# A change to a kernel

A Trainium2 kernel in Tile for eight cores. Each change is traced through the code before it is run; then its result is given, and at the end why.

## The inputs

From the reference program:

~~~python
kernel_name = 'mk_conv_preact_d2_conv_nchw256_49dd4a'
~~~

The reference program's inputs, by name, type and shape, before any split over the cores:

~~~text
x: bfloat16 [8, 256, 56, 56]
L0_conv_weight: bfloat16 [256, 2304]
L1_conv_qkv_w: bfloat16 [768, 256]
L1_conv_proj_w: bfloat16 [256, 512]
L1_conv_bn_gamma: bfloat16 [256]
L1_conv_bn_beta: bfloat16 [256]
L1_conv_bn_mean: bfloat16 [256]
L1_conv_bn_var: bfloat16 [256]
~~~

## The kernel

This version passes the check below. Lines that stand in the diff are not repeated here, as marked.

~~~python
import numpy as np
import ml_dtypes
from concourse import mybir, bass
from concourse.libnrt import PhysicalAddress, logical_to_physical_core_id
import concourse.replica_groups as rg
BF = mybir.dt.bfloat16
F32 = mybir.dt.float32
A = mybir.AluOpType
AF = mybir.ActivationFunctionType
ET = mybir.EngineType
NCORE = 8
TOK = 3136
H = 56
NW = 196
def input_shard_spec():
    return {"x": (("core_a", "core_b", "hbm"), None, None, None)}
def _consts():
    p = np.arange(128)
    win, i, j = p // 16, (p // 4) % 4, p % 4
    same = win[:, None] == win[None, :]
    near = (abs(i[:, None] - i[None, :]) <= 2) & (abs(j[:, None] - j[None, :]) <= 2)
    ident = np.eye(128)
    pool = (same & near) * 0.04
    h4 = (p % 32) // 8
    hm = (h4[:, None] == (np.arange(32) // 8)[None, :]) * 1.0
    h16 = p // 8
    e = np.zeros((128, 2, 32))
    for gg in range(2):
        e[p, gg, gg * 16 + h16] = 1.0
    sel = np.zeros((128, 2, 2, 2, 128))
    for s in range(2):
# ... lines 32 to 42 stand in the diff
    V, S, G, T = nc.vector, nc.scalar, nc.gpsimd, nc.tensor
    PSUM = bass.MemoryType.PSUM
# ... lines 45 to 66 stand in the diff
        Pm = cb[:, 128:256]
# ... lines 68 to 135 stand in the diff
                        for oh in range(2):
# ... lines 137 to 156 stand in the diff
                    pc = ps.tile([128, 448], F32, name="pc", tag="s")
                    n = 0
                    for kh in range(2):
                        for tp in range(9):
                            dy, dx = tp // 3, tp % 3
                            T.matmul(
                                pc[:].rearrange("p (h w) -> p h w", w=H),
                                lhsT=convT[:, kh, tp, oh * 128:(oh + 1) * 128],
                                rhs=xp[:, kh, 8 * k + dy:8 * k + dy + 8, dx + 1:dx + 57],
                                start=n == 0, stop=n == 17,
                            )
                            n += 1
                    dst = x1w[:, oh, k * 448:(k + 1) * 448].rearrange("p (s w i j) -> p s i w j", s=2, w=14, i=4)
                    for s in range(2):
                        V.tensor_tensor(
                            dst[:, s],
                            pc[:, s * 224:(s + 1) * 224].rearrange("p (i w j) -> p i w j", i=4, j=4),
                            xs[:, oh, k * 448 + s * 224:k * 448 + (s + 1) * 224].rearrange("p (i w j) -> p i w j", i=4, j=4),
# ... lines 175 to 353 stand in the diff
~~~

## The check

Each version is built for the chip and then run in the instruction-level simulator with its race detector on. The run must end, and the outputs must be finite and agree with the reference within bounds. A version can fail by a data race, a semaphore race, a deadlock, NaN or inf, wrong values, a read of memory that it has not written, or a refusal by the build. The simulator fills memory that was never written with NaN and refuses most reads of bytes that still belong to an earlier tile. Tile gives a tile its slot at its first write; tiles of one tag take their slots in the order in which the code first writes them, while other ready work may be reordered; a deadlock over slots is found when the kernel is built.

## Change 1, to the kernel above

~~~diff
--- before.py
+++ after.py
@@ -32,11 +32,11 @@
         for gg in range(2):
             for hf in range(2):
                 sel[32 * (2 * s + hf) + 16 * gg + h16, s, gg, hf, p] = 1.0
-    bf = np.concatenate([ident, pool, hm, e.reshape(128, -1), sel.reshape(128, -1)], 1)
+    ind = (win[:, None] == np.arange(8)[None, :]) * 1.0
+    bf = np.concatenate([ident, pool, hm, e.reshape(128, -1), sel.reshape(128, -1), ind], 1)
     gmat = (p[:, None] // 8 == p[None, :] // 8) / 8.0
-    par = np.stack([(win % 2 == 0), (win % 2 == 1)], 1) * 1.0
     eps = np.tile(np.array([1e-5, 1e-15]), (128, 1))
-    f32 = np.concatenate([gmat, par, eps], 1)
+    f32 = np.concatenate([gmat, eps], 1)
     return bf.astype(ml_dtypes.bfloat16), f32.astype(np.float32)
 def kernel(tc, ins, outs):
     nc = tc.nc
@@ -45,22 +45,21 @@
     cb_np, cf_np = _consts()
     cb_d = nc.inline_tensor(cb_np, name="cb")
     cf_d = nc.inline_tensor(cf_np, name="cf")
-    out_v = outs[0].rearrange("b (t p) h w -> b p t (h w)", p=128)
+    out_v = outs[0].rearrange("b (t p) h w -> p b t (h w)", p=128)
     vfix = float(0.04 / np.float32(ml_dtypes.bfloat16(0.04)))
-    chunks = [(512 * k, min(512, TOK - 512 * k)) for k in range(7)]
+    CH = 256
+    chunks = [(t, min(CH, TOK - t)) for t in range(0, TOK, CH)]
+    nch = len(chunks)
     done = [(t + n) // 224 for t, n in chunks]
-    groups = [(0 if k == 0 else done[k - 1], done[k]) for k in range(7)]
-    with (
-        tc.tile_pool(name="const", bufs=1) as cp,
-        tc.tile_pool(name="ps", bufs=4, space=PSUM) as ps,
-        tc.tile_pool(name="ps4", bufs=1, space=PSUM) as ps4,
-    ):
-        rcv = [
-            [cp.tile([128, 2, (b - a) * 224], BF, name=f"rcv{r}_{k}") for k, (a, b) in enumerate(groups)]
-            for r in range(1, NCORE)
-        ]
+    send_at = [1, 3, 5, 7, 9, 11, 12]
+    groups, prev = [], 0
+    for k in send_at:
+        groups.append((prev, done[k]))
+        prev = done[k]
+    with tc.tile_pool(name="const", bufs=1) as cp:
+        rcv = [cp.tile([128, 7, 2, (b - a) * 224], BF, name=f"rcv{k}") for k, (a, b) in enumerate(groups)]
         osb = [cp.tile([128, 2, (b - a) * 224], BF, name=f"osb{k}") for k, (a, b) in enumerate(groups)]
-        shared = [t[:] for row in rcv for t in row]
+        shared = [t[:] for t in rcv]
         cb = cp.tile([128, cb_np.shape[1]], BF, name="cbt")
         cf = cp.tile([128, cf_np.shape[1]], F32, name="cft")
         ident, IP = cb[:, 0:128], cb[:, 0:256]
@@ -68,68 +67,94 @@
         hm = cb[:, 256:288]
         Em = cb[:, 288:352].rearrange("p (g m) -> p g m", g=2)
         Sel = cb[:, 352:1376].rearrange("p (s g h m) -> p s g h m", s=2, g=2, h=2)
-        gmat, par = cf[:, 0:128], cf[:, 128:130]
-        eps_gn, eps_den = cf[:, 130:131], cf[:, 131:132]
-        convT = cp.tile([128, 2, 9, 256], BF, name="convT")
+        ind = cb[:, 1376:1384]
+        gmat = cf[:, 0:128]
+        eps_gn, eps_den = cf[:, 128:129], cf[:, 129:130]
         qkvT = cp.tile([128, 2, 768], BF, name="qkvT")
         projT = cp.tile([128, 4, 256], BF, name="projT")
         bias = cp.tile([128, 2], F32, name="bias")
         x1w = cp.tile([128, 2, TOK], BF, name="x1w")
-        x1n = cp.tile([128, 2, TOK], BF, name="x1n")
-        def group_norm_coeffs(stats, nst, pool, nm):
-            mv = pool.tile([128, 2], F32, name=f"mv{nm}")
-            V.bn_aggr(mv[:], stats)
-            me = pool.tile([128, 2], F32, name=f"me{nm}")
-            V.tensor_copy(me[:, 0:1], mv[:, 0:1])
-            V.scalar_tensor_tensor(me[:, 1:2], mv[:, 0:1], mv[:, 0:1], mv[:, 1:2], op0=A.mult, op1=A.add)
-            pg = ps.tile([128, 512], F32, name="pg", tag="s")
-            T.matmul(pg[:, 0:2], lhsT=gmat, rhs=me[:], start=True, stop=True)
-            gm = pool.tile([128, 2], F32, name=f"gm{nm}")
-            V.tensor_copy(gm[:], pg[:, 0:2])
-            nv = pool.tile([128, 1], F32, name=f"nv{nm}")
-            V.scalar_tensor_tensor(nv[:], gm[:, 0:1], gm[:, 0:1], gm[:, 1:2], op0=A.mult, op1=A.subtract)
-            lv = pool.tile([128, 1], F32, name=f"lv{nm}")
-            S.activation(lv[:], nv[:], AF.Ln, bias=eps_gn, scale=-1.0)
-            rn = pool.tile([128, 2], F32, name=f"rn{nm}")
-            S.activation(rn[:, 0:1], lv[:], AF.Exp, scale=-0.5)
-            V.scalar_tensor_tensor(rn[:, 1:2], gm[:, 0:1], -1.0, rn[:, 0:1], op0=A.mult, op1=A.mult)
-            return rn
-        with tc.tile_pool(name="p1", bufs=1) as p1:
+        vbd = [cp.tile([128, 2, 4, 512], BF, name=f"vbd{i}") for i in range(2)]
+        qbd = [cp.tile([128, 4, 4, CH], BF, name=f"qbd{i}") for i in range(2)]
+        with tc.tile_pool(name="p1", bufs=1) as p1, tc.tile_pool(name="ps", bufs=8, space=PSUM) as ps:
             xs = p1.tile([128, 2, TOK], BF, name="xs")
             xp = p1.tile([128, 2, 58, 60], BF, name="xp")
             wsb = p1.tile([128, 2, 2304], BF, name="wsb")
             qsb = p1.tile([128, 6, 256], BF, name="qsb")
             pw = p1.tile([128, 2, 512], BF, name="pw")
             bn = p1.tile([128, 4, 2], BF, name="bn")
+            convT = p1.tile([128, 2, 9, 256], BF, name="convT")
+            junk = p1.tile([128, 1], F32, name="junk")
             xv = ins["x"][0].rearrange("(t p) h w -> p t (h w)", p=128)
+            wv = ins["L0_conv_weight"].rearrange("(t p) f -> p t f", p=128)
+            HX = 1792
+            nc.sync.dma_start(out=xs[:, 0, 0:HX], in_=xv[:, 0, 0:HX])
             nc.scalar.dma_start(out=cf[:], in_=cf_d[:, :])
-            nc.scalar.dma_start(out=cb[:], in_=cb_d[:, :])
-            wv = ins["L0_conv_weight"].rearrange("(t p) f -> p t f", p=128)
-            for t in range(2):
-                nc.sync.dma_start(out=wsb[:, t], in_=wv[:, t])
-            for t in range(2):
-                nc.sync.dma_start(out=xs[:, t, 0:1792], in_=xv[:, t, 0:1792])
-                nc.sync.dma_start(out=xs[:, t, 1792:], in_=xv[:, t, 1792:])
+            nc.sync.dma_start(out=xs[:, 1, 0:HX], in_=xv[:, 1, 0:HX])
+            nc.scalar.dma_start(out=cb[:, 0:128], in_=cb_d[:, 0:128])
+            nc.sync.dma_start(out=xs[:, 0, HX:], in_=xv[:, 0, HX:])
+            nc.sync.dma_start(out=xs[:, 1, HX:], in_=xv[:, 1, HX:])
+            for kh in range(2):
+                nc.sync.dma_start(out=wsb[:, :, kh * 1152:(kh + 1) * 1152], in_=wv[:, :, kh * 1152:(kh + 1) * 1152])
+            nc.sync.dma_start(out=cb[:, 128:], in_=cb_d[:, 128:])
             qv = ins["L1_conv_qkv_w"].rearrange("(g h t d) c -> t g h d c", g=2, h=16, t=3)
             for t in range(3):
                 for g in range(2):
-                    nc.scalar.dma_start(out=qsb[:, t * 2 + g, :], in_=qv[t, g])
-            nc.scalar.dma_start(out=pw[:], in_=ins["L1_conv_proj_w"].rearrange("(t p) f -> p t f", p=128))
+                    nc.sync.dma_start(out=qsb[:, t * 2 + g, :], in_=qv[t, g])
+            nc.sync.dma_start(out=pw[:], in_=ins["L1_conv_proj_w"].rearrange("(t p) f -> p t f", p=128))
             for q, nm in enumerate(["gamma", "beta", "mean", "var"]):
-                nc.scalar.dma_start(out=bn[:, q, :], in_=ins[f"L1_conv_bn_{nm}"].rearrange("(t p) -> p t", p=128))
+                nc.sync.dma_start(out=bn[:, q, :], in_=ins[f"L1_conv_bn_{nm}"].rearrange("(t p) -> p t", p=128))
             for t in range(2):
                 G.memset(xp[:, t, 0, :], 0.0)
                 G.memset(xp[:, t, 57, :], 0.0)
                 G.memset(xp[:, t, 1:57, 0:2], 0.0)
                 G.memset(xp[:, t, 1:57, 58:60], 0.0)
+            for t in vbd + qbd:
+                G.memset(t[:].rearrange("p a b c -> p (a b c)"), 0.0)
+            def coeffs(me, nm):
+                pg = ps.tile([128, 512], F32, name="pg", tag="s")
+                T.matmul(pg[:, 0:2], lhsT=gmat, rhs=me, start=True, stop=True)
+                gm = cp.tile([128, 2], F32, name=f"gm{nm}")
+                V.tensor_copy(gm[:], pg[:, 0:2])
+                nv = cp.tile([128, 1], F32, name=f"nv{nm}")
+                V.scalar_tensor_tensor(nv[:], gm[:, 0:1], gm[:, 0:1], gm[:, 1:2], op0=A.mult, op1=A.subtract)
+                lv = cp.tile([128, 1], F32, name=f"lv{nm}")
+                S.activation(lv[:], nv[:], AF.Ln, bias=eps_gn, scale=-1.0)
+                rn = cp.tile([128, 2], F32, name=f"rn{nm}")
+                S.activation(rn[:, 0:1], lv[:], AF.Exp, scale=-0.5)
+                V.scalar_tensor_tensor(rn[:, 1:2], gm[:, 0:1], -1.0, rn[:, 0:1], op0=A.mult, op1=A.mult)
+                return rn
+            def aggregate(stats, nm):
+                mv = cp.tile([128, 2], F32, name=f"mv{nm}")
+                V.bn_aggr(mv[:], stats)
+                me = cp.tile([128, 2], F32, name=f"me{nm}")
+                V.tensor_copy(me[:, 0:1], mv[:, 0:1])
+                V.scalar_tensor_tensor(me[:, 1:2], mv[:, 0:1], mv[:, 0:1], mv[:, 1:2], op0=A.mult, op1=A.add)
+                return me
+            S.activation(junk[:], eps_gn, AF.Ln, bias=eps_gn)
+            st1 = p1.tile([128, 2, 7, 6], F32, name="st1")
+            sq = p1.tile([128, 2], F32, name="sq")
+            scr = p1.tile([128, HX], BF, name="scr")
+            S.activation(scr[:], xs[:, 1, 0:HX], AF.Copy, accum_out=sq[:, 0:1])
+            S.activation(scr[:], xs[:, 1, 0:HX], AF.Square, accum_out=sq[:, 1:2])
+            for k in range(7):
+                V.bn_stats(st1[:, 0, k], xs[:, 0, k * 448:(k + 1) * 448])
+            me0 = aggregate(st1[:, 0], "a0")
+            rn1 = [coeffs(me0[:], "a0")]
+            for k in range(4, 7):
+                V.bn_stats(st1[:, 1, k], xs[:, 1, k * 448:(k + 1) * 448])
+            me1 = aggregate(st1[:, 1, 4:7], "a1")
+            V.tensor_scalar(me1[:], me1[:], 3.0 / 7.0, None, op0=A.mult)
+            V.scalar_tensor_tensor(me1[:], sq[:], 1.0 / TOK, me1[:], op0=A.mult, op1=A.add)
+            rn1.append(coeffs(me1[:], "a1"))
             evac = [0]
             def copy_out(dst, src):
                 evac[0] += 1
                 if evac[0] % 2:
+                    S.activation(dst, src, AF.Copy)
+                else:
                     V.tensor_copy(dst, src)
-                else:
-                    S.activation(dst, src, AF.Copy)
-            for kh in range(2):
+            def conv_weights(kh):
                 for tp in range(0, 9, 3):
                     pt = ps.tile([128, 3, 2, 128], BF, name="pt", tag="s")
                     for dt_ in range(3):
@@ -137,20 +162,48 @@
                             wt = wsb[:, oh].rearrange("p (c k) -> p k c", k=9)[:, tp + dt_, kh * 128:(kh + 1) * 128]
                             T.transpose(pt[:, dt_, oh], wt, ident)
                     copy_out(convT[:, kh, tp:tp + 3, :].rearrange("p k o -> p (k o)"), pt[:].rearrange("p k t o -> p (k t o)"))
-            st1 = p1.tile([128, 2, 7, 6], F32, name="st1")
-            rn1 = []
-            for t in range(2):
-                for k in range(7):
-                    V.bn_stats(st1[:, t, k], xs[:, t, k * 448:(k + 1) * 448])
-                rn1.append(group_norm_coeffs(st1[:, t], 7, p1, f"a{t}"))
-            for k in range(7):
+            def normalise(t, r0, r1):
+                dst = xp[:, t, 1 + r0:1 + r1, 2:58]
+                src = xs[:, t, r0 * 56:r1 * 56].rearrange("p (h w) -> p h w", w=H)
+                if t == 0:
+                    V.tensor_scalar(dst, src, rn1[t][:, 0:1], rn1[t][:, 1:2], op0=A.mult, op1=A.add)
+                else:
+                    S.activation(dst, src, AF.Identity, bias=rn1[t][:, 1:2], scale=rn1[t][:, 0:1])
+            normalise(0, 0, 9)
+            conv_weights(0)
+            normalise(1, 0, 9)
+            conv_weights(1)
+            for a in range(9, 56, 8):
                 for t in range(2):
-                    dst = xp[:, t, 1 + 8 * k:9 + 8 * k, 2:58]
-                    src = xs[:, t, k * 448:(k + 1) * 448].rearrange("p (h w) -> p h w", w=H)
-                    if t == 0:
-                        V.tensor_scalar(dst, src, rn1[t][:, 0:1], rn1[t][:, 1:2], op0=A.mult, op1=A.add)
-                    else:
-                        S.activation(dst, src, AF.Identity, bias=rn1[t][:, 1:2], scale=rn1[t][:, 0:1])
+                    normalise(t, a, min(a + 8, 56))
+            def qkv_proj_weights():
+                bnf = p1.tile([128, 4, 2], F32, name="bnf")
+                V.tensor_copy(bnf[:], bn[:])
+                lb = p1.tile([128, 2], F32, name="lb")
+                S.activation(lb[:], bnf[:, 3, :], AF.Ln, bias=eps_gn)
+                inv = p1.tile([128, 2], F32, name="inv")
+                S.activation(inv[:], lb[:], AF.Exp, scale=-0.5)
+                V.tensor_tensor(inv[:], inv[:], bnf[:, 0, :], op=A.mult)
+                mi = p1.tile([128, 2], F32, name="mi")
+                V.tensor_tensor(mi[:], bnf[:, 2, :], inv[:], op=A.mult)
+                V.tensor_tensor(bias[:], bnf[:, 1, :], mi[:], op=A.subtract)
+                pws = p1.tile([128, 2, 4, 4, 32], BF, name="pws")
+                for t in range(2):
+                    V.tensor_scalar(
+                        pws[:, t].rearrange("p c g m -> p g c m"),
+                        pw[:, t].rearrange("p (g c m) -> p g c m", g=4, c=4),
+                        inv[:, t:t + 1], None, op0=A.mult,
+                    )
+                pt = ps.tile([128, 4, 2, 128], BF, name="ptp", tag="s")
+                for c in range(4):
+                    for oh in range(2):
+                        T.transpose(pt[:, c, oh], pws[:, oh, c].rearrange("p g m -> p (g m)"), ident)
+                copy_out(projT[:].rearrange("p c o -> p (c o)"), pt[:].rearrange("p c t o -> p (c t o)"))
+                for kh in range(2):
+                    pt = ps.tile([128, 6, 128], BF, name="ptq", tag="s")
+                    for q in range(6):
+                        T.transpose(pt[:, q], qsb[:, q, kh * 128:(kh + 1) * 128], ident)
+                    copy_out(qkvT[:, kh], pt[:].rearrange("p q o -> p (q o)"))
             st2 = p1.tile([128, 2, 7, 6], F32, name="st2")
             for k in range(7):
                 for oh in range(2):
@@ -175,179 +228,216 @@
                             op=A.add,
                         )
                     V.bn_stats(st2[:, oh, k], x1w[:, oh, k * 448:(k + 1) * 448])
-            bnf = p1.tile([128, 4, 2], F32, name="bnf")
-            V.tensor_copy(bnf[:], bn[:])
-            lb = p1.tile([128, 2], F32, name="lb")
-            S.activation(lb[:], bnf[:, 3, :], AF.Ln, bias=eps_gn)
-            inv = p1.tile([128, 2], F32, name="inv")
-            S.activation(inv[:], lb[:], AF.Exp, scale=-0.5)
-            V.tensor_tensor(inv[:], inv[:], bnf[:, 0, :], op=A.mult)
-            mi = p1.tile([128, 2], F32, name="mi")
-            V.tensor_tensor(mi[:], bnf[:, 2, :], inv[:], op=A.mult)
-            V.tensor_tensor(bias[:], bnf[:, 1, :], mi[:], op=A.subtract)
-            pws = p1.tile([128, 2, 4, 4, 32], BF, name="pws")
-            for t in range(2):
-                V.tensor_scalar(
-                    pws[:, t].rearrange("p c g m -> p g c m"),
-                    pw[:, t].rearrange("p (g c m) -> p g c m", g=4, c=4),
-                    inv[:, t:t + 1], None, op0=A.mult,
-                )
-            pt = ps.tile([128, 4, 2, 128], BF, name="ptp", tag="s")
-            for c in range(4):
-                for oh in range(2):
-                    src = pws[:, oh, c].rearrange("p g m -> p (g m)")
-                    T.transpose(pt[:, c, oh], src, ident)
-            copy_out(projT[:].rearrange("p c o -> p (c o)"), pt[:].rearrange("p c t o -> p (c t o)"))
-            for kh in range(2):
-                pt = ps.tile([128, 6, 128], BF, name="ptq", tag="s")
-                for q in range(6):
-                    T.transpose(pt[:, q], qsb[:, q, kh * 128:(kh + 1) * 128], ident)
-                copy_out(qkvT[:, kh], pt[:].rearrange("p q o -> p (q o)"))
-            rn2 = [group_norm_coeffs(st2[:, t], 7, cp, f"b{t}") for t in range(2)]
-            for a, b in ((0, 512), (512, 1536), (1536, TOK)):
-                for t in range(2):
-                    V.tensor_scalar(x1n[:, t, a:b], x1w[:, t, a:b], rn2[t][:, 0:1], rn2[t][:, 1:2], op0=A.mult, op1=A.add)
-            for t in range(2):
-                V.tensor_scalar(x1w[:, t], x1w[:, t], bias[:, t:t + 1], None, op0=A.add)
+                if k == 2:
+                    qkv_proj_weights()
+            rn2 = [coeffs(aggregate(st2[:, t], f"b{t}")[:], f"b{t}") for t in range(2)]
         with (
             tc.tile_pool(name="p2", bufs=2) as p2,
-            tc.collective(replica_groups=[list(range(NCORE))], shared_outs=shared, sems=7) as cc,
+            tc.tile_pool(name="pbig", bufs=3, space=PSUM) as pb,
+            tc.tile_pool(name="psml", bufs=2, space=PSUM) as ps,
+            tc.collective(replica_groups=[list(range(NCORE))], shared_outs=shared, sems=len(groups)) as cc,
         ):
-            v33 = [p2.tile([128, 2, 8, 33], BF, name=f"v33_{i}", bufs=1) for i in range(3)]
-            for t in v33:
-                G.memset(t[:, :, :, 32:33], 1.0)
-            blk = 0
-            for ck, (c0, cn) in enumerate(chunks):
-                qT = p2.tile([128, 2, 2, 512], BF, name="qT")
-                qz = p2.tile([128, 2, 2, 512], BF, name="qz")
-                qn = p2.tile([128, 2, 2, 512], BF, name="qn")
-                kvs = []
-                for b0 in range(0, cn, 128):
-                    bn_ = min(128, cn - b0)
-                    nw = bn_ // 16
-                    nr = bn_ // 32
-                    t0 = c0 + b0
-                    vv = v33[blk % 3]
-                    blk += 1
-                    pqk = ps.tile([128, 512], F32, name="pqk", tag="s")
-                    pv = ps.tile([128, 512], F32, name="pv", tag="s")
+            def big(nm):
+                return pb.tile([128, 1024], F32, name=nm, tag="b")
+            def small(nm):
+                return ps.tile([128, 512], F32, name=nm, tag="s")
+            st = [dict() for _ in chunks]
+            def blocks(i):
+                return [(b, min(128, chunks[i][1] - 128 * b)) for b in range((chunks[i][1] + 127) // 128)]
+            def norm(i):
+                t0, n = chunks[i]
+                xn = st[i]["xn"] = p2.tile([128, 2, CH], BF, name="xn")
+                for t in range(2):
+                    V.tensor_scalar(xn[:, t, 0:n], x1w[:, t, t0:t0 + n], rn2[t][:, 0:1], rn2[t][:, 1:2], op0=A.mult, op1=A.add)
+                for t in range(2):
+                    V.tensor_scalar(x1w[:, t, t0:t0 + n], x1w[:, t, t0:t0 + n], bias[:, t:t + 1], None, op0=A.add)
+            def qkv(i):
+                xn = st[i]["xn"]
+                raw = st[i]["raw"] = p2.tile([128, 2, 1024], BF, name="raw")
+                for b, m in blocks(i):
+                    pq = big("pqkv")
                     for kh in range(2):
-                        T.matmul(pqk[0:bn_], lhsT=x1n[:, kh, t0:t0 + bn_], rhs=qkvT[:, kh, 0:512], start=kh == 0, stop=kh == 1)
-                        T.matmul(pv[0:bn_, 0:256], lhsT=x1n[:, kh, t0:t0 + bn_], rhs=qkvT[:, kh, 512:768], start=kh == 0, stop=kh == 1)
-                    raw = p2.tile([128, 768], BF, name="raw")
-                    S.activation(raw[0:bn_, 0:512], pqk[0:bn_], AF.Copy)
-                    V.tensor_copy(vv[0:bn_, 0, :, 0:32], pv[0:bn_, 0:256].rearrange("p (g m) -> p g m", m=32))
-                    pp = ps.tile([128, 512], F32, name="pp", tag="s")
-                    T.matmul(pp[0:bn_, 0:256], lhsT=Pm[0:bn_, 0:bn_], rhs=raw[0:bn_, 256:512], start=True, stop=True)
-                    T.matmul(pp[0:bn_, 256:512].rearrange("p (g m) -> p g m", m=32), lhsT=Pm[0:bn_, 0:bn_], rhs=vv[0:bn_, 0, :, 0:32], start=True, stop=True)
-                    S.activation(raw[0:bn_, 512:768], pp[0:bn_, 0:256], AF.Copy)
-                    S.activation(vv[0:bn_, 1, :, 0:32], pp[0:bn_, 256:512].rearrange("p (g m) -> p g m", m=32), AF.Copy, scale=vfix)
-                    pq = ps.tile([128, 2, 2, 128], F32, name="pq", tag="s")
-                    for gg in range(2):
-                        ipv = IP.rearrange("p (s t) -> p s t", s=2)[0:bn_, :, 0:bn_]
-                        T.matmul(pq[:, gg, :, 0:bn_], lhsT=raw[0:bn_, gg * 128:(gg + 1) * 128], rhs=ipv, start=True, stop=True)
-                    S.activation(qT[:, :, :, b0:b0 + bn_].rearrange("p s g t -> p g s t"), pq[:, :, :, 0:bn_], AF.Relu)
-                    km = p2.tile([128, 2, 512], BF, name="km")
-                    for pr in range(2):
-                        V.tensor_scalar(km[0:bn_, pr], raw[0:bn_, 256:768], 0.0, par[0:bn_, pr:pr + 1], op0=A.max, op1=A.mult)
-                    pkv = ps4.tile([128, 4, 512], F32, name="pkv", tag="r4")
-                    for s in range(2):
-                        for gg in range(2):
-                            for pr in range(2):
-                                for r in range(nr):
-                                    for c in range(4):
-                                        o = ((s * 2 + gg) * 2 + pr) * 33
-                                        T.matmul(
-                                            pkv[32 * c:32 * c + 32, r, o:o + 33],
-                                            lhsT=km[32 * r:32 * r + 32, pr, s * 256 + gg * 128 + c * 32:s * 256 + gg * 128 + c * 32 + 32],
-                                            rhs=vv[32 * r:32 * r + 32, s, gg * 4 + c, :],
-                                            start=True, stop=True, tile_position=(32 * r, 32 * c),
-                                        )
-                    kv = p2.tile([128, 4, 8, 32], BF, name="kv", bufs=8)
-                    kvs.append(kv)
-                    pview = pkv[:, 0:nr, 0:264].rearrange("p r (g m) -> p r g m", m=33)
-                    zs = p2.tile([128, 4, 8], F32, name="zs")
-                    V.tensor_copy(
-                        zs[:, :, 0:nw].rearrange("p g (r q) -> p r g q", q=2),
-                        pview[:, :, :, 32].rearrange("p r (g q) -> p r g q", q=2),
-                    )
-                    V.tensor_tensor(
-                        kv[:, 0:nr],
-                        pview[:, :, :, 0:32],
-                        hm.unsqueeze(1).unsqueeze(1).broadcast_to([128, nr, 8, 32]),
-                        op=A.mult,
-                    )
-                    G.tensor_tensor(
-                        qz[:, :, :, b0:b0 + bn_].rearrange("p s g (w t) -> p (s g) w t", t=16),
-                        qT[:, :, :, b0:b0 + bn_].rearrange("p s g (w t) -> p (s g) w t", t=16),
-                        zs[:, :, 0:nw].unsqueeze(3).broadcast_to([128, 4, nw, 16]),
-                        op=A.mult,
-                    )
-                hn = cn // 2
-                pd = ps.tile([128, 512], F32, name="pd", tag="s")
+                        w = xn[:, kh, b * 128:b * 128 + m]
+                        T.matmul(pq[0:m, 0:512], lhsT=w, rhs=qkvT[:, kh, 0:512], start=kh == 0, stop=kh == 1)
+                        T.matmul(pq[0:m, 512:768], lhsT=w, rhs=qkvT[:, kh, 512:768], start=kh == 0, stop=kh == 1)
+                    S.activation(raw[0:m, b, 0:768], pq[0:m, 0:768], AF.Copy)
+            def pooled(i):
+                raw = st[i]["raw"]
+                kr = st[i]["kr"] = p2.tile([128, 2, 512], BF, name="kr", bufs=3)
+                bl = blocks(i)
+                m0, nb = bl[0][1], len(bl)
+                V.tensor_scalar(kr[0:m0, 0:nb, 0:256], raw[0:m0, 0:nb, 256:512], 0.0, None, op0=A.max)
+                for b, m in bl:
+                    pp = small("pp")
+                    T.matmul(pp[0:m, :], lhsT=Pm[0:m, 0:m], rhs=raw[0:m, b, 256:768], start=True, stop=True)
+                    S.activation(raw[0:m, b, 768:1024], pp[0:m, 256:512], AF.Copy, scale=vfix)
+                    S.activation(kr[0:m, b, 256:512], pp[0:m, 0:256], AF.Relu)
+                bd = vbd[i % 2]
+                for p in range(0, m0, 16):
+                    nc.sync.dma_start(out=bd[p:p + 16, 0:nb, (p // 16) % 4, :], in_=raw[p:p + 16, 0:nb, 512:1024])
+            def q_transposed(i, b):
+                if b >= len(blocks(i)):
+                    return
+                m = blocks(i)[b][1]
+                if b == 0:
+                    st[i]["qT"] = p2.tile([128, 2, 2, CH], BF, name="qT", bufs=3)
+                pq = small("pq")[:].rearrange("p (g s t) -> p g s t", g=2, s=2)
+                ipv = IP.rearrange("p (s t) -> p s t", s=2)[0:m, :, 0:m]
+                for gg in range(2):
+                    T.matmul(pq[:, gg, :, 0:m], lhsT=st[i]["raw"][0:m, b, gg * 128:(gg + 1) * 128], rhs=ipv, start=True, stop=True)
+                S.activation(st[i]["qT"][:, :, :, b * 128:b * 128 + m].rearrange("p s g t -> p g s t"), pq[:, :, :, 0:m], AF.Relu)
+            def z_and_qz(i):
+                n = chunks[i][1]
+                bl = blocks(i)
+                nw, nb = bl[0][1] // 16, len(bl)
+                pz = small("pz")[:, 0:64].rearrange("p (b g w) -> p b g w", b=2, g=4)
+                for b, m in bl:
+                    for g in range(4):
+                        T.matmul(pz[:, b, g, 0:nw], lhsT=st[i]["kr"][0:m, b, g * 128:(g + 1) * 128], rhs=ind[0:m, 0:nw], start=True, stop=True)
+                zs = p2.tile([128, 4, 2, 8], F32, name="zs")
+                V.tensor_copy(zs[:, :, 0:nb, 0:nw], pz[:, 0:nb, :, 0:nw].rearrange("p b g w -> p g b w"))
+                qz = st[i]["qz"] = p2.tile([128, 4, CH], BF, name="qz")
+                G.tensor_tensor(
+                    qz[:, :, 0:n].rearrange("p g (w t) -> p g w t", t=16),
+                    st[i]["qT"][:, :, :, 0:n].rearrange("p s g (w t) -> p (s g) w t", t=16),
+                    zs[:].rearrange("p g b w -> p g (b w)")[:, :, 0:n // 16].unsqueeze(3).broadcast_to([128, 4, n // 16, 16]),
+                    op=A.mult,
+                )
+            def denominators(i):
+                hn = chunks[i][1] // 2
+                pd = small("pd")
                 for s in range(2):
                     for hf in range(2):
                         j = 2 * s + hf
                         for gg in range(2):
-                            T.matmul(pd[32 * j:32 * j + 32, 0:hn], lhsT=Em[:, gg], rhs=qz[:, s, gg, hf * hn:(hf + 1) * hn], start=gg == 0, stop=gg == 1, tile_position=(0, 32 * j))
-                ld = p2.tile([128, 256], F32, name="ld")
+                            T.matmul(pd[32 * j:32 * j + 32, 0:hn], lhsT=Em[:, gg], rhs=st[i]["qz"][:, 2 * s + gg, hf * hn:(hf + 1) * hn], start=gg == 0, stop=gg == 1, tile_position=(0, 32 * j))
+                ld = p2.tile([128, CH // 2], F32, name="ld")
                 S.activation(ld[:, 0:hn], pd[:, 0:hn], AF.Ln, bias=eps_den)
-                rd = p2.tile([128, 256], BF, name="rd")
+                rd = st[i]["rd"] = p2.tile([128, CH // 2], BF, name="rd")
                 S.activation(rd[:, 0:hn], ld[:, 0:hn], AF.Exp, scale=-1.0)
+            def q_over_den(i):
+                n = chunks[i][1]
+                hn = n // 2
+                pr = big("prd")[:].rearrange("p (s g t) -> p s g t", s=2, g=2)
                 for s in range(2):
                     for gg in range(2):
-                        pr_ = ps.tile([128, 512], F32, name="prd", tag="s")
                         for hf in range(2):
-                            T.matmul(pr_[:, hf * hn:(hf + 1) * hn], lhsT=Sel[:, s, gg, hf], rhs=rd[:, 0:hn], start=True, stop=True)
-                        V.tensor_tensor(qn[:, s, gg, 0:cn], qT[:, s, gg, 0:cn], pr_[:, 0:cn], op=A.mult)
-                pn = ps4.tile([128, 4, 512], F32, name="pn", tag="r4")
-                for w in range(cn // 16):
-                    bi, wr = w // 8, w % 8
-                    for g4 in range(4):
-                        for c in range(4):
-                            T.matmul(
-                                pn[32 * g4:32 * g4 + 32, c, w * 16:w * 16 + 16],
-                                lhsT=kvs[bi][32 * c:32 * c + 32, wr // 2, g4 * 2 + wr % 2, :],
-                                rhs=qn[32 * c:32 * c + 32, g4 // 2, g4 % 2, w * 16:w * 16 + 16],
-                                start=True, stop=True, tile_position=(32 * c, 32 * g4),
-                            )
-                att = p2.tile([128, 4, 512], BF, name="att")
-                S.activation(att[:, :, 0:cn], pn[:, :, 0:cn], AF.Copy)
+                            T.matmul(pr[:, s, gg, hf * hn:(hf + 1) * hn], lhsT=Sel[:, s, gg, hf], rhs=st[i]["rd"][:, 0:hn], start=True, stop=True)
+                qn = p2.tile([128, 4, CH], BF, name="qn")
+                V.tensor_tensor(qn[:, :, 0:n], st[i]["qT"][:, :, :, 0:n].rearrange("p s g t -> p (s g) t"), pr[:, :, :, 0:n].rearrange("p s g t -> p (s g) t"), op=A.mult)
+                for c in range(4):
+                    nc.sync.dma_start(out=qbd[i % 2][32 * c:32 * c + 32, :, c, 0:n], in_=qn[32 * c:32 * c + 32, :, 0:n])
+            def k_t_v(i):
+                kv = st[i]["kv"] = p2.tile([128, 2, 32, 32], BF, name="kv", bufs=2)
+                for b, m in blocks(i):
+                    nr = m // 64
+                    pkv = big("pkv")[:].rearrange("p (r c) -> p r c", r=2)
+                    for g in range(4):
+                        for r in range(nr):
+                            for c in range(4):
+                                o = g * 128 + c * 32
+                                T.matmul(
+                                    pkv[32 * c:32 * c + 32, r, g * 128:(g + 1) * 128].rearrange("p (w m) -> p w m", w=4),
+                                    lhsT=st[i]["kr"][64 * r:64 * r + 64, b, o:o + 32],
+                                    rhs=vbd[i % 2][64 * r:64 * r + 64, b, :, o:o + 32],
+                                    start=True, stop=True, tile_position=(64 * r, 32 * c),
+                                )
+                    V.tensor_tensor(
+                        kv[:, b, 0:16 * nr],
+                        pkv[:, 0:nr].rearrange("p r (a m) -> p (r a) m", m=32),
+                        hm.unsqueeze(1).broadcast_to([128, 16 * nr, 32]),
+                        op=A.mult,
+                    )
+            def q_kv(i):
+                n = chunks[i][1]
+                pn = big("pn")
+                for w in range(n // 16):
+                    b, r, w4 = w // 8, (w // 4) % 2, w % 4
+                    for g in range(4):
+                        T.matmul(
+                            pn[32 * g:32 * g + 32, w * 64:(w + 1) * 64].rearrange("p (c t) -> p c t", c=4),
+                            lhsT=st[i]["kv"][:, b, r * 16 + g * 4 + w4, :],
+                            rhs=qbd[i % 2][:, g, :, w * 16:(w + 1) * 16],
+                            start=True, stop=True, tile_position=(0, 32 * g),
+                        )
+                att = st[i]["att"] = p2.tile([128, 4, CH], BF, name="att")
+                S.activation(
+                    att[:, :, 0:n].rearrange("p c (w t) -> p c w t", t=16),
+                    pn[:, 0:4 * n].rearrange("p (w c t) -> p c w t", c=4, t=16),
+                    AF.Copy,
+                )
+            def project(i):
+                c0, n = chunks[i]
+                py = small("py")[:].rearrange("p (o t) -> p o t", o=2)
                 for oh in range(2):
-                    py = ps.tile([128, 512], F32, name="py", tag="s")
                     for c in range(4):
-                        T.matmul(py[:, 0:cn], lhsT=projT[:, c, oh * 128:(oh + 1) * 128], rhs=att[:, c, 0:cn], start=c == 0, stop=c == 3)
+                        T.matmul(py[:, oh, 0:n], lhsT=projT[:, c, oh * 128:(oh + 1) * 128], rhs=st[i]["att"][:, c, 0:n], start=c == 0, stop=c == 3)
+                for oh in range(2):
                     t = c0
-                    while t < c0 + cn:
-                        st = t // 224
-                        n = min(224 * (st + 1), c0 + cn) - t
-                        gi = next(k for k, (a, b) in enumerate(groups) if a <= st < b)
-                        w0 = (t - 224 * st) // 16
-                        dst = osb[gi][:, oh, (st - groups[gi][0]) * 224:(st - groups[gi][0] + 1) * 224]
-                        dst = dst.rearrange("p (i w j) -> p w i j", i=4, j=4)[:, w0:w0 + n // 16]
+                    while t < c0 + n:
+                        sp = t // 224
+                        m = min(224 * (sp + 1), c0 + n) - t
+                        gi = next(k for k, (a, b) in enumerate(groups) if a <= sp < b)
+                        w0 = (t - 224 * sp) // 16
+                        dst = osb[gi][:, oh, (sp - groups[gi][0]) * 224:(sp - groups[gi][0] + 1) * 224]
                         V.tensor_tensor(
-                            dst,
-                            py[:, t - c0:t - c0 + n].rearrange("p (w i j) -> p w i j", i=4, j=4),
-                            x1w[:, oh, t:t + n].rearrange("p (w i j) -> p w i j", i=4, j=4),
+                            dst.rearrange("p (i w j) -> p w i j", i=4, j=4)[:, w0:w0 + m // 16],
+                            py[:, oh, t - c0:t - c0 + m].rearrange("p (w i j) -> p w i j", i=4, j=4),
+                            x1w[:, oh, t:t + m].rearrange("p (w i j) -> p w i j", i=4, j=4),
                             op=A.add,
                         )
-                        t += n
-                ga, gb = groups[ck]
-                nc.sync.dma_start(out=out_v[0, :, :, ga * 224:gb * 224], in_=osb[ck][:])
+                        t += m
+            def exchange(snd, rec):
                 for arm in tc.SwitchCoreId([ET.Pool, ET.SP], n=128):
                     me = arm.logical % 8
                     base = arm.logical - me
                     pa0 = PhysicalAddress.from_phys(logical_to_physical_core_id(base))
                     if me != 0:
-                        mask = rg.get_dma_mask_from_physical(arm.pa.phys, pa0.phys)
-                        cc.remote_dma(rcv[me - 1][ck][:], osb[ck][:], remote_sem=cc.sems[ck], pid=pa0.pnc, routing_id=pa0.rid, dma_engine_mask=mask)
-                    else:
-                        if ck == 0:
+                        if snd is not None:
+                            mask = rg.get_dma_mask_from_physical(arm.pa.phys, pa0.phys)
+                            cc.remote_dma(rcv[snd][:, me - 1], osb[snd][:], remote_sem=cc.sems[snd], pid=pa0.pnc, routing_id=pa0.rid, dma_engine_mask=mask)
+                        continue
+                    if snd is not None:
+                        a, b = groups[snd]
+                        nc.sync.dma_start(out=out_v[:, 0, :, a * 224:b * 224], in_=osb[snd][:])
+                    if rec is not None:
+                        if rec == 0:
                             cc.wait_entry_barrier(synchronizes=[])
                         inc = sum(
                             bin(rg.get_dma_mask_from_physical(logical_to_physical_core_id(base + r), pa0.phys)).count("1")
                             for r in range(1, 8)
                         )
-                        cc.wait_inc(cc.sems[ck], inc, acquire=[rcv[r][ck][:] for r in range(7)])
-                        for r in range(7):
-                            nc.sync.dma_start(out=out_v[r + 1, :, :, ga * 224:gb * 224], in_=rcv[r][ck][:])
+                        cc.wait_inc(cc.sems[rec], inc, acquire=[rcv[rec][:]])
+                        a, b = groups[rec]
+                        nc.sync.dma_start(
+                            out=out_v[:, 1:8, :, a * 224:b * 224].rearrange("p r t n -> p (r t) n"),
+                            in_=rcv[rec][:].rearrange("p r t n -> p (r t) n"),
+                        )
+            norm(0)
+            for i in range(nch + 3):
+                now, prev, prev2, prev3 = (j if 0 <= j < nch else None for j in (i, i - 1, i - 2, i - 3))
+                if now is not None:
+                    qkv(now)
+                if prev is not None:
+                    denominators(prev)
+                if prev3 is not None:
+                    project(prev3)
+                    if prev3 in send_at:
+                        k = send_at.index(prev3)
+                        exchange(k, k - 1 if k else None)
+                if prev is not None:
+                    k_t_v(prev)
+                if now is not None:
+                    pooled(now)
+                if prev is not None:
+                    q_over_den(prev)
+                if now is not None:
+                    q_transposed(now, 0)
+                if prev2 is not None:
+                    q_kv(prev2)
+                if now is not None:
+                    q_transposed(now, 1)
+                    z_and_qz(now)
+                if i + 1 < nch:
+                    norm(i + 1)
+            exchange(None, len(groups) - 1)
~~~

### Trace

1. Hunks in order.
 - `_consts`: appends `ind` to the bf16 constants and drops `par` from the fp32 ones.
 - Setup: `out_v` re-axed to `p b t n`, chunks of 256 tokens, `send_at`, merged `rcv` tiles, PSUM pools moved inward.
 - Persistent tiles: `convT` goes to `p1`, `x1n` leaves, `vbd` and `qbd` (two each) arrive.
 - Loads: reordered and split, mostly on `nc.sync`.
 - Group norm 1: half of channel tile 1 is summed on ScalarE. `normalise` uses uneven row bands.
 - `qkv_proj_weights` is called at k == 2.
 - Attention: a software pipeline over 13 chunks, with block-diagonal operands and tags "b" (3 × 2 banks) and "s" (2 × 1 bank).
 - `exchange(snd, rec)`: receives lag sends by one group.

2. Constants. The old width is 128+128+32+64+1024 = 1376, so `ind = cb[:, 1376:1384]` is exactly the appended part. In fp32, `gmat` is 0:128 and eps 128:130, which matches `eps_gn, eps_den = cf[:, 128:129], cf[:, 129:130]`. The split load of `cb` at 128 covers every column. Closed.

3. Chunks and groups. 3136 = 12·256 + 64, so nch = 13. `done` at 1, 3, 5, 7, 9, 11, 12 is 2, 4, 6, 9, 11, 13, 14. Groups are (0,2),(2,4),(4,6),(6,9),(9,11),(11,13),(13,14), with no gap. Chunk 1 ends at 512, past 448, so group 0 is complete after `project(1)`. Tokens 448..511 go to `osb[1]`.

4. SBUF, in bytes per partition with tiles rounded to 32.
 - `cp`: rcv 87808, osb 12544, cb 2784, cf 544, qkvT 3072, projT 2048, bias 32, x1w 12544, vbd 16384, qbd 16384, and 24 small statistics tiles 768. Total 154912.
 - `p1`: xs 12544, xp 13920, wsb 9216, qsb 3072, pw 2048, bn 32, convT 9216, junk 32, st1 352, sq 32, scr 3584, st2 352, four small tiles 128, pws 2048. Total 56576.
 - Sum 211488. The Trainium skill's SBUF page puts about 208 KiB, 212992, as usable. It fits by about 1,300 bytes, a thin margin.
 - `p2`: xn 2048, raw 8192, kr 6144, qT 6144, zs 512, qz 4096, ld 1024, rd 512, qn 4096, kv 8192, att 4096. That is 45056, less than `p1`, which has closed by then.

5. PSUM space. Phase one uses 8 one-bank slots, the largest tile being `ptp` at 2048 bytes. Phase two uses 3·2 + 2·1 = 8 banks. The first `ps` closes before the second opens. `coeffs` captures `ps` but its last call, for `rn2`, stands inside the first scope.

6. Group norm 1. HX = 1792 = 4·448; `bn_stats` covers k = 4..6, 1344 tokens. `me1` is scaled by 3/7 = 1344/3136, then `sq/TOK` is added. The columns are sum and sum of squares, matching (mean, E[x²]). `accum_out` is fp32. Does it fold onto unwritten `sq`? The activation gives its own sum as the accumulator output, so nothing in these lines reads `sq` before it is written.

7. Weights and normalisation. The `wsb` halves are 1152 = 128·9 elements, which is one `kh` range of c. Bands 0:9, 9:17, ..., 49:56 cover rows 0 to 55. The interior of `xp` and its pads are all written before conv reads columns 1..58. `bias`, `projT` and `qkvT` are written at k = 2 of the conv loop, before `norm(0)`.

8. `qkv` and `pooled`. `pq[0:m, 0:512]` and `pq[0:m, 512:768]` are different banks, so the interleaved kh groups do not clear each other's bits. The pooling matmul is 512 wide, one bank. Is all of `raw[..., 512:1024]` written when the DMA copies it? 512:768 comes from `qkv`, 768:1024 from the scaled copy, and both blocks precede the DMA. A two-block chunk always has m = 128 twice; the last has one block of 64, so `m0` and `nb` describe every block.

9. `k_t_v`. `vbd` is [128, 2, 4, 512]; window rows p..p+15 get slot (p//16)%4, other slots hold the memset zeros. With K = 64 the four windows separate into 4·32 columns. Do row tiles 0 and 64 share a PSUM bank? `pkv` is split as `r=2` with 512 fp32 each, so r = 0 and r = 1 write different banks. That closes the row-tile collision in the PSUM page of the Trainium skill. Column starts 32c fit the output partitions. All 512 columns of each used bank are written before the masked read. In the last chunk nr = 1, so rows 0..63 only, freshly rewritten.

10. `q_kv`. `kv` index r·16 + g·4 + w4 equals the (r a) merge, since a runs over 16 and g·128 + w·32 is its position. `qbd` slot c is nonzero only on partitions 32c..32c+31, so K = 128 gives four separate head groups. Columns w·64..w·64+63 never cross 512. All row starts are 0. `att` reads `4*n` columns, all written.

11. Denominators. `pz[:, b, g, 0:nw]` uses `ind`, giving per-window sums of `kr`; g = 2s+gg agrees with the `qT` merge (s g). For chunk 12, zs[..., 0, 0:4] is written and the flattened 0:4 is read. `pd` groups sit in distinct quadrants 32j, each finished before the next. GpSimd reads only SBUF (`qT`, `zs`), so no PSUM access there.

12. Slots and reuse at a middle trip i = 5. `qkv(5)` takes the slot of raw[3], whose readers ended in trip 3. `pooled(5)` writes vbd[1], last read by `k_t_v(3)` in trip 4. `q_over_den(4)` writes qbd[0], last read by `q_kv(2)` in trip 4. `k_t_v(4)` takes the slot of kv[2], read in trip 4. att[3] replaces att[1], projected in trip 4. kr and qT have 3 slots and a life of two trips. Every PSUM tile is consumed within its own function, so no slot cycle forms.

13. Residual. `norm(i)` reads x1w, then adds bias in place; `project(i)` comes three trips later. The order is tracked by tile accesses.

14. Exchange. Trips run to i = 15, so `project(12)` sends group 6, and `exchange(None, 6)` receives it. Receives are 0..6 once each. The entry barrier still precedes the first wait, in `exchange(1, 0)`. Each of the 7 senders writes `rcv[snd][:, me - 1]`, disjoint slices; the wait uses the sum over r and acquires the whole tile. Can core 0's wait starve peers? They never wait on core 0's results in these lines. Seven semaphores match seven groups. Arms of other cores are empty in the last call; nothing printed makes that illegal.

15. Output. `out_v[:, 1:8]` merges r and t: the r step 802816 is twice the t step 401408, so the merge is regular. On the SBUF side the steps merge too. Core 0's own slab uses index 0.

16. Weighing. No certain fault was found. The riskiest new access is the pair of 64-row tiles in `k_t_v`, closed by `rearrange("p (r c) -> p r c", r=2)`, which gives each r its own bank. Residual doubt lies in the SBUF margin of about 1,300 bytes and in the builder's handling of slices of shared tiles. The forecast is that the version passes.

Verdict before the run: it passes the check (chance of passing: 80 in 100).

### Result

The version passed the check.

## Why change 1 passed

A near version read memory that it had not written, or went out of bounds:

~~~text
concourse.bass_interp.WorkerFailure: Worker process crashed during simulation: 1 (exit code 1), 2 (exit code 1), 3 (exit code 1), 4 (exit code 1), 5 (exit code 1), 6 (exit code 1), 7 (exit code 1), 8 (exit code 1)
Worker 1 raised ValueError: raw_678: access pattern [[131072, 2], [1024, 32], [1, 512]] at element offset 512, with 2-byte elements, spans bytes [1024, 65536) of each partition, counted from the tensor's first byte there, but the tensor's bytes there are [0, 4096). On trn2 a run past the end does not wrap into the next partition: it lands on whatever is allocated after the tensor in the same one. Keep the access inside the tensor, or allocate one tensor that covers the whole range
[cut]
~~~

From that version to this one:

~~~diff
--- before.py
+++ after.py
@@ -274,10 +274,6 @@
                     S.activation(kr[0:m, b, 256:512], pp[0:m, 0:256], AF.Relu)
                 bd = vbd[i % 2]
-                for w in range(4):
-                    if m0 == 128:
-                        o = bd[:].rearrange("(r w l) b s c -> w s r l b c", r=2, w=4)[w, w]
-                        nc.sync.dma_start(out=o, in_=raw[:, :, 512:1024].rearrange("(r w l) b c -> w r l b c", r=2, w=4)[w])
-                    else:
-                        nc.sync.dma_start(out=bd[16 * w:16 * w + 16, 0, w, :], in_=raw[16 * w:16 * w + 16, 0, 512:1024])
+                for p in range(0, m0, 16):
+                    nc.sync.dma_start(out=bd[p:p + 16, 0:nb, (p // 16) % 4, :], in_=raw[p:p + 16, 0:nb, 512:1024])
             def q_transposed(i, b):
                 if b >= len(blocks(i)):
~~~

The easiest place to break was the block-diagonal fill of `vbd` in `pooled`, which must move each 16-row window to slot `(p // 16) % 4`. The deciding rule is in the message and in the Trainium skill's SBUF and DMA pages: a DMA takes partitions from dim 0 alone, and later steps run inside a partition.

The near version viewed `raw` as `"(r w l) b c -> w r l b c"`. One `raw` row is 2048 elements, so r steps 64 × 2048 = 131072. The 16 values of l (step 2048) and 2 of b (step 1024) merge into `[1024, 32]`. Dim 0 is therefore r with count 2, and l becomes a step along the row. Offset 512 is w = 0; the run ends at (512 + 31·1024 + 512)·2 = 65536 bytes, in a tensor of 4096. The message names `raw`; the destination view of `bd` has the same form and is likely at fault too, not run alone.

Here `for p in range(0, m0, 16):` issues one copy per window: `raw[p:p + 16, 0:nb, 512:1024]` into `bd[p:p + 16, 0:nb, (p // 16) % 4, :]`. Dim 0 is sixteen consecutive partitions and the later dims stay within the row. That is 8 copies for m0 = 128 and 4 for m0 = 64.

On a chip. No chip run of this version is shown, and a pass in the simulator leaves that open.

The trace in hindsight. The forecast was right. Steps 8 to 12 carried it, but none tested the partition dimension of the DMAs into `vbd`; step 8 checked only that the copied bytes were written and that `m0` and `nb` describe every block, and step 16 called the `k_t_v` row tiles riskiest.

Step 1, "Half of channel tile 1 is summed on ScalarE", is false: 1792 of 3136 is 4/7. Step 13, "three trips later", is false: `norm(i + 1)` is issued in trip i and `project` of that chunk in trip i+4, four later (`norm(0)` stands before the loop).

Step 14's "nothing printed makes that illegal" was a guess. The result settles it, the thin SBUF margin and the shared-tile slices for build and simulator.

To carry over. When a DMA scatters blocks of partitions of an SBUF tile, write out its [step, count] list: only dim 0 may step partitions, and every later dim must stay within the tile's row.
